# A change to a kernel

A Trainium2 kernel in raw Bass. Each change is traced through the code before it is run; then its result is given, and at the end why.

## The inputs

From the reference program:

~~~python
kernel_name = 'mk_gps_d1_gnn_r8_305a37'
~~~

The reference program's inputs, by name, type and shape:

~~~text
x: float32 [12500, 256]
src: int32 [200000]
dst: int32 [200000]
L0_gnn_weight: float32 [256, 256]
L0_gnn_attn_l: float32 [4, 64]
L0_gnn_attn_r: float32 [4, 64]
L0_mix_Wq: float32 [256, 256]
L0_mix_Wk: float32 [256, 256]
L0_mix_Wv: float32 [256, 256]
L0_mix_Wm: float32 [256, 256]
L0_mix_W1: float32 [512, 512]
L0_mix_W2: float32 [512, 256]
L0_mix_g1: float32 [256]
L0_mix_b1: float32 [256]
L0_mix_g2: float32 [256]
L0_mix_b2: float32 [256]
L0_ffn_sW1: float32 [256, 256]
L0_ffn_sb1: float32 [256]
L0_ffn_sW2: float32 [256, 128]
L0_ffn_sb2: float32 [128]
L0_ffn_sW3: float32 [128, 256]
L0_ffn_sb3: float32 [256]
L0_ffn_eW1: float32 [4, 256, 128]
L0_ffn_eb1: float32 [4, 128]
L0_ffn_eW2: float32 [4, 128, 64]
L0_ffn_eb2: float32 [4, 64]
L0_ffn_eW3: float32 [4, 64, 256]
L0_ffn_eb3: float32 [4, 256]
L0_ffn_gW: float32 [256, 4]
L0_ffn_gb: float32 [4]
~~~

## The kernel

This version passes the check below. Parts that the changes do not touch are left out, as marked.

~~~python
from contextlib import ExitStack
import concourse.bass as bass
from concourse import mybir
F32 = mybir.dt.float32
F32R = mybir.dt.float32r
I32 = mybir.dt.int32
ALU = mybir.AluOpType
ACT = mybir.ActivationFunctionType
AXX = mybir.AxisListType.X
N_NODES = 12500
C = 256
HEADS, HEAD_CH = 4, 64
# ... lines 13 to 17 left out
T = 4
GR = R * T
NG = -(-N_NODES // GR)
LAST_T = 2
LAST_R = (N_NODES - (NG - 1) * GR) // LAST_T
LAST_AT = (NG - 1) * GR
CK = C // P
BANK = 512
XT_W = C + HEADS
XA_W = XT_W + HEADS
# ... lines 28 to 34 stand in the diff
                              ("sW3", 1, 256), ("eW1", 8, 128), ("eW3", 2, 256)):
    W_AT[_name] = (W_TOTAL, _cols)
    W_TOTAL += _chunks * _cols
SEMAPHORES = (
    "base", "den", "den_rows", "dx", "e1_mm", "e1_relu", "e2_hi", "e2_lo", "e2_mm", "e2_relu", "e2g",
    "g_hi", "g_split", "gate_rows", "gates", "gath0", "gath1", "gb", "gnn", "gw", "h_lo", "h_mm", "h_relu", "hb_mm", "ident", "lg", "lg_mm", "lt_mm",
    "idx0", "idx1", "k_exp", "kden", "k_hi", "k_mm", "k_split", "kf", "kvT", "kv_mm", "kx", "kxT", "kxs", "kxt_mm", "mT",
    "mT_hi", "m_mm", "m_norm", "masks", "mt", "mv_m", "mv_x1", "mv_y", "mv_z", "out", "out_mm", "p1_act",
    "p1_dve", "p1_pe", "p1_pool", "q", "q_den", "q_exp", "q_min", "q_mm", "qz", "qz_hi", "rs_m", "rs_x1", "rs_y",
    "rs_z", "s1_lo", "s1_mm", "s1_relu", "s2_lo", "s2_mm", "s2_out", "s2_relu", "scaleT", "scale_t", "soft_exp", "soft_sub",
    "st0", "st1", "t", "tab0", "tab1", "tables", "top_exp", "w2", "w2_mean", "w_first", "w_hi", "w_later", "w_lo",
    "w_split1", "wk", "wk_split", "xT_free", "xl0", "xl1", "xo0", "xo1", "x0", "x1", "x1T", "x1T_hi", "x1t", "x_split", "xmid", "xn1", "xr_hi",
# ... lines 47 to 49 left out
def gps_layer(nc, A):
    ctx = ExitStack()
    with ctx:
        def sb(name, shape, dt=F32, stack=ctx):
            return stack.enter_context(nc.sbuf_tensor(name, shape, dt))
        S = {name: ctx.enter_context(nc.semaphore("s_" + name)) for name in SEMAPHORES}
# ... lines 56 to 63 left out
        def due(count):
            return not isinstance(count, int) or count > 0
# ... lines 66 to 111 left out
        LX, LM, LY, LZ = (0, 4), 1, 2, 3
# ... lines 113 to 120 left out
        row_n = sb("row_n", [R, T, C])
# ... lines 122 to 158 left out
        base = sb("base", [R, T, C])
        xmid = [sb(f"xmid{n}", [R, T, C]) for n in range(2)]
# ... lines 161 to 176 left out
        scaleT = sb("scaleT", [P, GR], F32R)
        mT_hi = sb("mT_hi", [P, CK, GR], F32R)
        mT_lo = sb("mT_lo", [P, CK, GR], F32R)
# ... lines 180 to 194 left out
        def colT(b, n=None, t=T):
            return psum[:, b, 0:t * R] if n is None else psum[:, b:b + n, 0:t * R]
# ... lines 197 to 202 left out
        def wslice(t, name, chunk, lo=0, n=None):
            at, cols = W_AT[name]
            at += chunk * cols + lo
            return t[:, at:at + (cols if n is None else n)]
# ... lines 207 to 244 left out
        def _(sp):
# ... lines 246 to 343 left out
            def phase2(i, par, a=True, c=True, more=True, next_xT=True):
                if next_xT:
                    sp.wait_ge(S["xT_free"], i)
                    load_xT(i + 1, 1 - par)
                if a and more:
                    sp.wait_ge(S[f"gath{par}"], 8 * dma16(i, par))
                    load_idx(sp, i + 2, par)
                if c:
                    if due(i - 1):
                        sp.wait_ge(S["out"], i - 1)
                    in_two(sp, out_rows[0][i - 2], flat(xmid[par]), f"st{par}")
                if a and more:
                    sp.wait_ge(S["t"], i + 1)
                    load_x(i + 2, par, "y")
                    load_rn(i + 2, par)
            sp.wait_ge(S["gath0"], 8 * dma16(0, 0))
            load_idx(sp, 2, 0)
            sp.wait_ge(S["xT_free"], 1)
# ... lines 362 to 368 left out
            steps(sp, phase2, 2, NG - 4)
            for i in range(NG - 4, NG - 2):
                phase2(i, i % 2)
            for i in range(NG - 2, NG + 1):
                phase2(i, i % 2, a=i < NG, more=False, next_xT=i + 1 < NG)
            for pair in range(2):
                cols = slice(pair * C, (pair + 1) * C)
                sp.wait_ge(S["t_out"], pair + 1)
                in_two(sp, out_rows[1][:, cols], flat(xmid[0])[:, cols], "st0", LAST_R)
# ... lines 378 to 380 left out
        def _(pe):
            def transposes(src, b, done, norm=None, before=0, t=T):
                for j in range(t):
                    if norm is not None:
                        pe.wait_ge(S[norm], before + j + 1)
                    for c in range(CK):
                        last = pe.transpose(psum[:, b + c, j * R:(j + 1) * R], src[:, j, c * P:(c + 1) * P],
                                            ident[0:R, 0:R])
                last.then_inc(S[done], 1)
# ... lines 390 to 427 left out
            def phase1(v, par, kx=True, more=True):
                p1_k(v, par)
                if more:
# ... lines 431 to 435 left out
            def hidden(name, chunk, o, b, x, n=CK, t=T):
                for c in range(n):
                    last = split_mm(pe, colT(b, t=t), (wslice(w_hi, name, chunk + c, o * P, P),
# ... lines 439 to 441 left out
            def p2_q(i, par, bank=6):
                pe.wait_ge(S[f"xl{par}"], 2 * dma16(i, par))
                for q in range(CK):
                    last = hidden("Wq", 0, q, bank + q, (xT_hi[par], xT_lo[par]), t=tiles(i))
                last.then_inc(S["q_mm"], 1)
# ... lines 447 to 453 left out
            def p2_expand(i, bank=6):
                pe.wait_ge(S["den_rows"], i + 1)
                for q in range(CK):
                    pe.matmul(colT(bank + q, t=tiles(i)), den_sel[:, q, :], rdenT[:, 0:tiles(i) * R], start=True,
# ... lines 458 to 467 left out
            def w1_part(half, o, b, x, t=T):
                for c in range(CK):
                    k = 2 * half + c
                    last = split_mm(pe, colT(b, t=t),
                                    (wslice(w_hi, "W1", k, o * P, P), wslice(w_lo, "W1", k, o * P, P)),
                                    (x[0][:, c, 0:t * R], x[1][:, c, 0:t * R]), k == 0, k == 3)
                return last
# ... lines 475 to 485 left out
            phase1(NG - 1, (NG - 1) % 2, more=False)
# ... lines 487 to 494 left out
            p2_q(0, 0, 2)
# ... lines 496 to 511 left out
            w1_part(0, 0, 4, (xT_hi[0], xT_lo[0]))
# ... lines 513 to 530 left out
                    for j in range(t):
                        last = pe.matmul(psum[j * QUAD:(j + 1) * QUAD, 1, 0:R], gate_w[:, c, :], tile(zf, c, j),
                                         start=c == 0, stop=c == CK - 1)
                last.then_inc(S["lg_mm"], 1)
            def second_experts(i, q, t=T):
                pe.wait_ge(S["e1_relu"], 4 * (i - 2) + 2 * q + 2)
                for m in range(2):
                    e = 2 * q + m
# ... lines 539 to 568 stand in the diff
                p2_logits(i)
                p2_den(i, Q_BANK)
                hidden("sW1", 0, 1, 0, zT).then_inc(S["s1_mm"], 1)
                pe.wait_ge(S["h_relu"], 4 * (i - 1) + 4)
                for e in range(EXPERTS):
                    if e == 1:
                        pe.wait_ge(S["s1_relu"], 2 * (i - 2) + 1)
                        pe.wait_ge(S["lg"], i - 1)
                        pe.transpose(psum[0:R, 5, 0:P], logitsT[:], ident[:]).then_inc(S["lt_mm"], 1)
                    hidden("eW1", 2 * e, 0, E1_BANKS[e], zT).then_inc(S["e1_mm"], 1)
# ... lines 579 to 588 left out
                pe.wait_ge(S["scaleT"], i - 1)
                pe.wait_ge(S["s2_out"], i - 1)
                for q in range(2):
                    last = pe.matmul(colT(4 + q), gate_sel[:, q, :], scaleT[:], start=True, stop=True)
# ... lines 593 to 595 left out
                w1_part(0, 0, 4, xT, tiles(i))
                w1_part(0, 1, 5, xT, tiles(i))
                pe.wait_ge(S["s2_lo"], i - 1)
                pe.wait_ge(S["e2_relu"], 2 * (i - 1))
                for j in range(T):
                    out = rowt(2, j)
                    pe.matmul(out, scaleT[:, j * R:(j + 1) * R], out_bias[:], start=True, stop=False)
# ... lines 603 to 626 left out
            def spread_gates(i, t=T):
                pe.wait_ge(S["scaleT"], i - 1)
                pe.wait_ge(S["s2_out"], i - 1)
                for q in range(2):
                    last = pe.matmul(colT(4 + q, t=t), gate_sel[:, q, :], scaleT[:, 0:t * R], start=True, stop=True)
                last.then_inc(S["gb"], 1)
            def out_shared(i, banks, lows, t=T):
                pe.wait_ge(S["t_s2"], lows)
                pe.wait_ge(S["e2_relu"], 2 * (i - 1))
                for j in range(t):
                    pe.matmul(psum[0:R, banks[j], 0:C], scaleT[:, j * R:(j + 1) * R], out_bias[:], start=True, stop=False)
# ... lines 638 to 644 left out
            def last_turn():
                i, xT_old, mT, t = NG, (xT_hi[1 - NG % 2], xT_lo[1 - NG % 2]), (mT_hi, mT_lo), LAST_T
                pe.wait_ge(S["y"], i - 1)
                transposes(row_n, 0, "mt", "m_norm", T * (i - 1), t)
                w1_part(0, 2, 6, xT_old, t)
                w1_part(0, 3, 7, xT_old, t)
                pe.wait_ge(S["mT"], i)
                for o in range(2):
                    w1_part(1, o, 4 + o, mT, t).then_inc(S["h_mm"], 1)
                transposes(row_z, 0, "zt", "z_norm", T * (i - 2))
                for o in range(2, 4):
                    w1_part(1, o, 4 + o, mT, t).then_inc(S["h_mm"], 1)
# ... lines 657 to 705 left out
            def turn0():
                p2_q(1, 1, 2)
                pe.wait_ge(S["g_split"], 1)
                p2_m(0)
                w1_part(0, 1, 5, (xT_hi[0], xT_lo[0]))
            def turn1():
                xT0, xT1, mT = (xT_hi[0], xT_lo[0]), (xT_hi[1], xT_lo[1]), (mT_hi, mT_lo)
                p2_den(1, 2)
                transposes(row_n, 0, "mt", "m_norm", 0)
                w1_part(0, 2, 6, xT0)
                w1_part(0, 3, 7, xT0).then_inc(S["xT_free"], 1)
                pe.wait_ge(S["mT"], 1)
                for o in range(2):
                    w1_part(1, o, 4 + o, mT).then_inc(S["h_mm"], 1)
                p2_expand(1, 2)
                for o in range(2, 4):
                    w1_part(1, o, 4 + o, mT).then_inc(S["h_mm"], 1)
                pe.wait_ge(S["h_relu"], 2)
                w1_part(0, 0, 4, xT1)
                w1_part(0, 1, 5, xT1)
                pe.wait_ge(S["h_relu"], 4)
                p2_m(1)
                pe.wait_ge(S["h_lo"], 2)
                for pair in range(2):
                    for j in (2 * pair, 2 * pair + 1):
                        for k in range(4):
# ... lines 732 to 742 stand in the diff
            end_turn()
        @block.scalar
        def _(act):
            def normalize(out, src, which, done, t=T):
                for j in range(t):
                    act.activation(out[:, j, :], src(j), ACT.Identity, bias=nm[which][:, j:j + 1],
                                   scale=rs[which][:, j:j + 1]).then_inc(S[done], 1)
            def p1_norm(v, par):
# ... lines 751 to 756 left out
            def p1_copyT(v, par):
# ... lines 758 to 763 left out
                act.activation(x1T_hi[par][:, :, 0:t * R], colT(0, 2, t), ACT.Copy).then_inc(S["x1T_hi"], 1)
            def phase1(v, par, more=2):
# ... lines 766 to 770 left out
                if more >= 1:
                    p1_copyT(v + 1, 1 - par)
                for pair in range(2):
# ... lines 774 to 779 left out
                    act.activation(als[par][:, to, :], psum[0:R, of, XT_W:XA_W], ACT.Copy)
                    act.activation(xts[par][:, to, :], psum[0:R, of, 0:XT_W], ACT.Copy).then_inc(S["xts"], 1)
                if more >= 2:
# ... lines 783 to 790 left out
            for v in range(NG - 3, NG):
                phase1(v, v % 2, more=NG - 1 - v)
# ... lines 793 to 802 left out
                act.activation(w_hi[:, lo:hi], w_raw[:, lo:hi], ACT.Copy).then_inc(S["w_hi"], 1)
            def p2_exp(i):
                act.wait_ge(S["q_min"], i + 1)
                n = tiles(i) * R
                act.activation(qf[:, :, 0:n], qf[:, :, 0:n], ACT.Exp).then_inc(S["q_exp"], 1)
            p2_exp(0)
            act.wait_ge(S["kxt_mm"], 1)
            act.activation(kxT[:], psum[:, 4:6, 0:C], ACT.Copy).then_inc(S["kxT"], 1)
            act.wait_ge(S["p1_pe"], 1)
            act.activation(g_hi[:], psum[:, 5, :].rearrange("p (q n) -> p q n", q=CK),
                           ACT.Copy).then_inc(S["g_hi"], 1)
            act.drain().then_inc(S["p1_act"], 1)
            def relu_split(out, hi, b, bias, count, mm, done, t=T):
                if due(count):
                    act.wait_ge(S[mm], count)
                act.activation(out[:, 0:t * R], colT(b, t=t), ACT.Relu, bias=bias)
                act.activation(hi[:, 0:t * R], colT(b, t=t), ACT.Relu, bias=bias).then_inc(S[done], 1)
            def copy_scales(i, t=T):
                act.wait_ge(S["scale_t"], i - 1)
                for j in range(t):
                    last = act.activation(scaleT[0:QUAD, j * R:(j + 1) * R], psum[j * QUAD:(j + 1) * QUAD, 5, 0:R],
                                          ACT.Copy)
                last.then_inc(S["scaleT"], 1)
            def expert(i, e, bank, t=T):
                act.wait_ge(S["e1_mm"], 4 * (i - 2) + e + 1)
                act.activation(e1[:, e, 0:t * R], colT(bank, t=t), ACT.Relu,
                               bias=e1_bias[:, e:e + 1]).then_inc(S["e1_relu"], 1)
            def soft_exp(i, a, c):
# ... lines 831 to 846 stand in the diff
                act.wait_ge(S["zT"], i - 1)
                act.activation(zf[:], colT(0, 2), ACT.Copy).then_inc(S["zf"], 1)
                act.wait_ge(S["h_lo"], 2 * (i - 1))
                for o in range(2, 4):
                    relu_split(relu[1][:, o - 2, :], h_hi[:, o, :], 4 + o, h_bias[:, o:o + 1],
                               4 * (i - 1) + o + 1, "h_mm", "h_relu")
                act.wait_ge(S["s2_lo"], i - 2)
                for o in range(2):
                    relu_split(relu[2][:, o, :], s1_hi[:, o, :], 5 if o == 0 else 0, s1_bias[:, o:o + 1],
                               2 * (i - 2) + o + 1, "s1_mm", "s1_relu")
                    if o == 0:
                        act.wait_ge(S["lg_mm"], i - 1)
                        act.activation(logitsT[:], psum[:, 1, 0:R], ACT.Copy).then_inc(S["lg"], 1)
                for e in range(EXPERTS):
                    expert(i, e, E1_BANKS[e])
                    if e == 2:
                        soft_exp(i, True, True)
                act.wait_ge(S["gates"], i - 1)
                act.activation(top_e[:], soft_e[:, 0, :, :], ACT.Exp).then_inc(S["top_exp"], 1)
                copy_scales(i)
                query_high(i)
                act.wait_ge(S["s1_lo"], i - 1)
                second_shared(i, 4)
                act.wait_ge(S["h_lo"], 2 * (i - 1) + 1)
                second_experts(i)
                message_rows(i)
            def s1_and_logits(i, t=T):
# ... lines 874 to 876 left out
                for o in range(2):
                    relu_split(relu[2][:, o, :], s1_hi[:, o, :], 5 if o == 0 else 0, s1_bias[:, o:o + 1],
                               2 * (i - 2) + o + 1, "s1_mm", "s1_relu", t)
                    if o == 0:
                        act.wait_ge(S["lg_mm"], i - 1)
                        act.activation(logitsT[:], psum[:, 1, 0:R], ACT.Copy).then_inc(S["lg"], 1)
# ... lines 883 to 885 left out
            def second_shared(i, bank=S2_BANK, t=T):
                act.wait_ge(S["s2_mm"], i - 1)
                n = t * R
                act.activation(relu[2][:, 0, 0:n], colT(bank, t=t), ACT.Relu,
                               bias=s2_bias[:, 0:1]).then_inc(S["s2_out"], 1)
                act.drain()
                act.activation(s2_hi[:, 0:n], relu[2][:, 0, 0:n], ACT.Copy).then_inc(S["s2_relu"], 1)
            def second_experts(i, t=T):
                n = t * R
                for q in range(2):
                    act.wait_ge(S["e2_mm"], 2 * (i - 2) + q + 1)
                    act.activation(relu[0][:, q, 0:n], colT(2 + q, t=t), ACT.Relu,
                                   bias=e2_bias[:, q:q + 1]).then_inc(S["e2_relu"], 1)
                for q in range(2):
                    act.wait_ge(S["e2g"], 2 * (i - 2) + q + 1)
                    act.activation(h_hi[:, q, 0:n], relu[0][:, q, 0:n], ACT.Copy).then_inc(S["e2_hi"], 1)
            def last_turn():
                i, par, t = NG, NG % 2, LAST_T
                act.wait_ge(S["mt"], i)
                act.activation(mT_hi[:, :, 0:t * R], colT(0, 2, t), ACT.Copy).then_inc(S["mT_hi"], 1)
                act.wait_ge(S["rs_z"], i - 1)
                act.wait_ge(S["zt"], i - 2)
                normalize(row_z, lambda j: xmid[par][:, j, :], LZ, "z_norm")
                act.wait_ge(S["e2_lo"], i - 2)
                for o in range(2):
                    relu_split(relu[0][:, o, :], h_hi[:, o, :], 4 + o, h_bias[:, o:o + 1],
                               4 * (i - 1) + o + 1, "h_mm", "h_relu", t)
                    if o == 0:
                        act.wait_ge(S["zt"], i - 1)
                        act.activation(z_hi[:], colT(0, 2), ACT.Copy).then_inc(S["z_hi"], 1)
                act.wait_ge(S["zT"], i - 1)
                act.activation(zf[:], colT(0, 2), ACT.Copy).then_inc(S["zf"], 1)
                act.wait_ge(S["h_lo"], 2 * (i - 1))
                for o in range(2, 4):
                    relu_split(relu[1][:, o - 2, :], h_hi[:, o, :], 4 + o, h_bias[:, o:o + 1],
                               4 * (i - 1) + o + 1, "h_mm", "h_relu", t)
                s1_and_logits(i)
                expert(i, 0, LAST_E1[0])
                soft_exp(i, False, True)
# ... lines 925 to 933 left out
            def end_turn():
# ... lines 935 to 937 left out
                normalize(row_z, lambda j: xmid[par][:, j, :], LZ, "z_norm", t)
                act.wait_ge(S["zt"], i - 1)
                act.activation(z_hi[:, :, 0:n], colT(0, 2, t), ACT.Copy).then_inc(S["z_hi"], 1)
                act.wait_ge(S["zT"], i - 1)
                act.activation(zf[:, :, 0:n], colT(0, 2, t), ACT.Copy).then_inc(S["zf"], 1)
                s1_and_logits(i, t)
                expert(i, 0, 1, t)
                soft_exp(i, False, True)
# ... lines 946 to 954 left out
            def query_high(i):
                for q in range(CK):
                    act.wait_ge(S["q_den"], 2 * i + q + 1)
                    n = tiles(i) * R
                    act.activation(z_hi[:, q, 0:n], qf[:, q, 0:n], ACT.Copy).then_inc(S["qz_hi"], 1)
            def message_rows(i):
                act.wait_ge(S["rs_m"], i + 1)
                t = tiles(i)
                normalize(row_n, lambda j: rowt(6, j, t), LM, "m_norm", t)
            def turn0():
                query_high(0)
                p2_exp(1)
                message_rows(0)
                soft_exp(0, True, False)
            def turn1():
                act.wait_ge(S["mt"], 1)
                leave_phase1(act)
                act.activation(mT_hi[:], colT(0, 2), ACT.Copy).then_inc(S["mT_hi"], 1)
                for o in range(4):
                    relu_split(relu[o // 2][:, o % 2, :], h_hi[:, o, :], 4 + o, h_bias[:, o:o + 1], o + 1,
                               "h_mm", "h_relu")
# ... lines 976 to 986 stand in the diff
            end_turn()
        @block.vector
        def _(dve):
            tt, ts, stt = dve.tensor_tensor, dve.tensor_scalar, dve.scalar_tensor_tensor
            def stats(which, tiles, src):
                for j in tiles:
                    dve.bn_stats(bn[which % 4][:, j, :], src(j))
            def aggregate(which, done):
                dve.drain()
                for j in range(T):
                    last = dve.bn_aggr(mv[which][:, j, :], bn[which % 4][:, j, :])
                last.then_inc(S[done], 1)
            def p1_stats(v, par):
# ... lines 1000 to 1004 left out
                stats(LX[par], range(tiles(v)), lambda j: xb[par][:, j, :])
                aggregate(LX[par], "mv_x1")
            def p1_lowT(v, par):
# ... lines 1008 to 1010 left out
                tt(x1T_lo[par][:, :, now], colT(0, 2, t), x1T_hi[par][:, :, now], ALU.subtract).then_inc(S["x1T"], 1)
            def phase1(v, par, more=2):
# ... lines 1013 to 1019 left out
                if more >= 2:
# ... lines 1021 to 1026 left out
                if more >= 1:
# ... lines 1028 to 1034 left out
            tt(wk_lo[:], wk_raw[:], wk_hi[:], ALU.subtract).then_inc(S["wk_split"], 1)
# ... lines 1036 to 1048 left out
            tt(wx_lo[:], wx_raw[:], wx_hi[:], ALU.subtract).then_inc(S["w_split1"], 1)
# ... lines 1050 to 1083 left out
            def second_parts(n):
                dve.wait_ge(S["w_hi"], n + 1)
                lo, hi = plain_parts[n]
                tt(w_lo[:, lo:hi], w_raw[:, lo:hi], w_hi[:, lo:hi], ALU.subtract).then_inc(S["w_lo"], 1)
                if n == 1:
                    for k in range(4):
                        stt(wslice(w_lo, "W2", k), wslice(w_raw, "W2", k), w2_nmean[:, k:k + 1],
                            wslice(w_hi, "W2", k), ALU.add, ALU.subtract)
            def feature_low(i, bank=6):
                dve.wait_ge(S["q_mm"], i + 1)
                if due(2 * i):
                    dve.wait_ge(S["qz_hi"], 2 * i)
                t = tiles(i)
                ts(qf[:, :, 0:t * R], colT(bank, 2, t), 0.0, None, ALU.min).then_inc(S["q_min"], 1)
            def feature_high(i, bank=6):
                dve.wait_ge(S["q_exp"], i + 1)
                t = tiles(i)
                now = qf[:, :, 0:t * R]
                stt(now, colT(bank, 2, t), 0.0, now, ALU.max, ALU.add).then_inc(S["q"], 1)
            for v in range(NG - 3, NG):
                phase1(v, v % 2, more=NG - 1 - v)
                if v == NG - 3:
                    small_constants()
                else:
                    second_parts(v - (NG - 3) - 1)
            feature_low(0, 2)
            dve.wait_ge(S["w_hi"], 3)
            for c in range(CK):
                stt(wslice(w_lo, "W1", 2 + c), wslice(w_raw, "W1", 2 + c), g1_col[:, c:c + 1],
                    wslice(w_hi, "W1", 2 + c), ALU.mult, ALU.subtract)
# ... lines 1114 to 1117 left out
            feature_high(0, 2)
# ... lines 1119 to 1126 left out
            def soft_chain_in(i, par, a, c):
                if a:
                    dve.wait_ge(S[f"gath{par}"], 8 * dma16(i, par))
                    tt(soft[:, 1, :, :], ag[par][:], xg[par][:, :, C:C + HEADS], ALU.add)
                    dve.drain()
                if c:
                    dve.wait_ge(S["lt_mm"], i - 1)
                    rows = psum[0:R, 5, 0:P].rearrange("p (j n) -> p j n", j=T)
                    tt(soft[:, 0, :, :], rows[:, :, 0:EXPERTS],
                       gb_bc[:].unsqueeze(1).broadcast_to([R, T, EXPERTS]), ALU.add)
                if a:
                    stt(soft[:, 1, :, :], soft[:, 1, :, :], 0.01, soft[:, 1, :, :], ALU.mult, ALU.max)
                s, m = soft_views(soft, a, c)
                dve.drain()
                dve.reduce_max(m, s, AXX)
                dve.drain()
                tt(s, s, m.unsqueeze(3).broadcast_to(s.shape), ALU.subtract).then_inc(S["soft_sub"], 1)
# ... lines 1144 to 1146 left out
            def soft_chain_out(i, a, c):
                s, m = soft_views(soft_e, a, c)
                dve.wait_ge(S["soft_exp"], i + 1)
                dve.reduce_sum(m, s, AXX)
                dve.drain()
                dve.reciprocal(m, m)
                dve.drain()
                last = tt(s, s, m.unsqueeze(3).broadcast_to(s.shape), ALU.mult)
                if c:
                    last.then_inc(S["gates"], 1)
                dve.drain()
# ... lines 1158 to 1168 left out
            def top_weights(i):
# ... lines 1170 to 1187 left out
                tt(scale_rows[:, :, at:at + EXPERTS], top_e[:], top_hi[:], ALU.subtract).then_inc(S["gate_rows"], 1)
# ... lines 1189 to 1204 left out
            def y_stats_end(i, t=T):
                if due(2 * i):
                    dve.wait_ge(S["w2"], 2 * i)
                stats(LY, pair_of(1, t), lambda j: rowt(0, j, t))
                aggregate(LY, "mv_y")
            def residual(v, par, tiles):
                if 0 in tiles:
                    if due(4 * dma16(v, par)):
                        dve.wait_ge(S[f"y{par}"], 4 * dma16(v, par))
                for j in tiles:
                    last = stt(base[:, j, :], xb[par][:, j, :], rn2[par][:, 0, j:j + 1], b2_bc[:], ALU.mult, ALU.add)
                if T - 1 in tiles:
                    last.then_inc(S["t"], 1)
            def graph_layer(v, par):
                dve.drain()
                if due(v):
                    dve.wait_ge(S["base"], v)
                for h in range(HEADS):
                    for j in range(tiles(v)):
                        part = xg[par][:, j, h * HEAD_CH:(h + 1) * HEAD_CH]
                        al = soft_e[:, 1, j, h:h + 1]
                        if h == 0:
                            last = ts(gnn[:, j, :], part, al, rn2[par][:, 1, j:j + 1], ALU.mult, ALU.add)
                        else:
                            last = stt(gnn[:, j, :], part, al, gnn[:, j, :], ALU.mult, ALU.add)
# ... lines 1230 to 1250 stand in the diff
                    if due(i - 1):
                        dve.wait_ge(S["z_hi"], i - 1)
# ... lines 1253 to 1259 stand in the diff
                    dve.wait_ge(S["s1_relu"], 2 * (i - 1))
                    tt(s1_lo[:], relu[2][:], s1_hi[:], ALU.subtract).then_inc(S["s1_lo"], 1)
                if a:
                    one_over_den(i, Q_BANK)
                if c:
                    soft_chain_in(i, par, a, c)
                    dve.drain()
                    compare(i)
                    soft_chain_out(i, a, c)
                    top_weights(i)
                if b:
                    if due(2 * i - 1):
                        dve.wait_ge(S["w2"], 2 * i - 1)
                    if due(i - 1):
                        dve.wait_ge(S["rs_y"], i - 1)
                    stats(LY, (0, 1), lambda j: rowt(0, j))
                if b and not c:
                    y_stats_end(i)
                if a:
                    t = tiles(i)
                    now = slice(0, t * R)
                    for q in range(CK):
                        dve.wait_ge(S["dx"], 2 * i + q + 1)
                        tt(qf[:, q, now], qf[:, q, now], colT(6 + q, t=t), ALU.mult).then_inc(S["q_den"], 1)
                    for q in range(CK):
                        dve.wait_ge(S["qz_hi"], 2 * i + q + 1)
                        last = tt(z_lo[:, q, now], qf[:, q, now], z_hi[:, q, now], ALU.subtract)
                    last.then_inc(S["qz"], 1)
                if b and c:
                    y_stats_end(i)
                if c:
# ... lines 1291 to 1294 left out
                    for q in range(2):
                        tt(relu[0][:, q, :], relu[0][:, q, :], colT(4 + q), ALU.mult).then_inc(S["e2g"], 1)
                if a:
                    if due(i):
                        dve.wait_ge(S["rs_m"], i)
                    for pair in range(2):
                        dve.wait_ge(S["m_mm"], 2 * i + pair + 1)
                        stats(LM, pair_of(pair, t), lambda j: rowt(6, j, t))
                    aggregate(LM, "mv_m")
                if c:
                    for q in range(2):
                        if due(2 * (i - 2) + q + 1):
                            dve.wait_ge(S["e2_hi"], 2 * (i - 2) + q + 1)
                        last = tt(h_lo[:, q, :], relu[0][:, q, :], h_hi[:, q, :], ALU.subtract)
                    last.then_inc(S["e2_lo"], 1)
                if b:
                    if due(i):
                        dve.wait_ge(S["rs_y"], i)
                    if due(2 * dma16(i - 3, 1 - par)):
                        dve.wait_ge(S[f"st{1 - par}"], 2 * dma16(i - 3, 1 - par))
                    for j in range(T):
                        last = stt(xmid[1 - par][:, j, :], rowt(0, j), rs[LY][:, j:j + 1], g2_bc[:],
# ... lines 1317 to 1321 left out
                    tt(xmid[1 - par][:], xmid[1 - par][:], base[:], ALU.add).then_inc(S["xmid"], 1)
# ... lines 1323 to 1325 left out
                    stats(LZ, range(T), lambda j: xmid[1 - par][:, j, :])
                    aggregate(LZ, "mv_z")
                if a and not c:
                    dve.drain()
                    soft_chain_in(i, par, a, c)
                    soft_chain_out(i, a, c)
                if c:
                    if due(i - 1):
                        dve.wait_ge(S["out_mm"], i - 1)
                    tt(xmid[par][:], xmid[par][:], rows4(2), ALU.add).then_inc(S["out"], 1)
            def gated(i, t=T):
                now = slice(0, t * R)
                dve.wait_ge(S["gb"], i - 1)
                for q in range(2):
                    dve.wait_ge(S["e2_relu"], 2 * (i - 2) + q + 1)
                    tt(relu[0][:, q, now], relu[0][:, q, now], colT(4 + q, t=t), ALU.mult).then_inc(S["e2g"], 1)
                for q in range(2):
                    dve.wait_ge(S["e2_hi"], 2 * (i - 2) + q + 1)
                    last = tt(h_lo[:, q, now], relu[0][:, q, now], h_hi[:, q, now], ALU.subtract)
                last.then_inc(S["e2_lo"], 1)
            def s2_low(i, t=T):
                now = slice(0, t * R)
                dve.wait_ge(S["s2_relu"], i - 1)
                tt(s2_lo[:, now], relu[2][:, 0, now], s2_hi[:, now], ALU.subtract).then_inc(S["t_s2"], 1)
            def z_low(i, t=T):
                now = slice(0, t * R)
                dve.wait_ge(S["z_hi"], i - 1)
                tt(z_lo[:, :, now], colT(0, 2, t), z_hi[:, :, now], ALU.subtract).then_inc(S["zT"], 1)
            def last_turn():
                i, par, t = NG, NG % 2, LAST_T
                now = slice(0, t * R)
                to = xmid[1 - par]
                residual(i - 1, 1 - par, (0,))
                dve.wait_ge(S["mT_hi"], i)
                tt(mT_lo[:, :, now], colT(0, 2, t), mT_hi[:, :, now], ALU.subtract).then_inc(S["mT"], 1)
                graph_layer(i - 1, 1 - par)
                z_low(i)
                residual(i - 1, 1 - par, (1,))
# ... lines 1364 to 1366 left out
                soft_chain_in(i, par, False, True)
                dve.drain()
                compare(i)
                soft_chain_out(i, False, True)
                top_weights(i)
                dve.wait_ge(S["w2"], 2 * i - 1)
                dve.wait_ge(S["rs_y"], i - 1)
                stats(LY, pair_of(0, t), lambda j: rowt(0, j, t))
                y_stats_end(i, t)
                dve.wait_ge(S["rs_y"], i)
                dve.wait_ge(S[f"st{1 - par}"], 2 * dma16(i - 3, 1 - par))
                for j in range(t):
                    last = stt(to[:, j, :], rowt(0, j, t), rs[LY][:, j:j + 1], g2_bc[:], ALU.mult, ALU.mult)
# ... lines 1380 to 1384 left out
                stats(LZ, range(t), lambda j: to[:, j, :])
                aggregate(LZ, "mv_z")
                s2_low(i)
                gated(i)
            def end_turn():
# ... lines 1390 to 1393 left out
                for pair in range(2):
                    at, b = xmid[1 - par][:, 2 * pair:2 * pair + 2, :], LAST_OUT[2 * pair]
                    last = tt(at, at, psum[0:R, b:b + 2, 0:C], ALU.add)
                last.then_inc(S["out"], 1)
                soft_chain_in(i, par, False, True)
# ... lines 1399 to 1401 left out
                tt(s1_lo[:, :, now], relu[2][:, :, now], s1_hi[:, :, now], ALU.subtract).then_inc(S["t_s1"], 1)
                soft_chain_out(i, False, True)
# ... lines 1404 to 1406 left out
                for j in range(t):
                    at = xmid[par][:, j, :]
                    dve.wait_ge(S["out_mm"], i - 2 + j + 1)
                    tt(at, at, psum[0:R, END_OUT[j], 0:C], ALU.add).then_inc(S["t_out"], 1)
            def over_den(i, bank):
                for q in range(CK):
                    dve.wait_ge(S["dx"], 2 * i + q + 1)
                    tt(qf[:, q, :], qf[:, q, :], colT(bank + q), ALU.mult).then_inc(S["q_den"], 1)
            def query_low(i):
                for q in range(CK):
                    dve.wait_ge(S["qz_hi"], 2 * i + q + 1)
                    last = tt(z_lo[:, q, :], qf[:, q, :], z_hi[:, q, :], ALU.subtract)
                last.then_inc(S["qz"], 1)
            def message_stats(i):
                if due(i):
                    dve.wait_ge(S["rs_m"], i)
                for pair in range(2):
                    dve.wait_ge(S["m_mm"], 2 * i + pair + 1)
                    stats(LM, (2 * pair, 2 * pair + 1), lambda j: rowt(6, j))
                aggregate(LM, "mv_m")
            def turn0():
# ... lines 1428 to 1433 left out
                tt(g_lo[:], psum[:, 5, :].rearrange("p (q n) -> p q n", q=CK), g_hi[:],
                   ALU.subtract).then_inc(S["g_split"], 1)
                query_low(0)
                dve.drain()
                feature_low(1, 2)
                message_stats(0)
                feature_high(1, 2)
                dve.drain().then_inc(S["p1_dve"], 1)
                soft_chain_in(0, 0, True, False)
            def turn1():
                one_over_den(1, 2)
                leave_phase1(dve)
# ... lines 1446 to 1478 stand in the diff
            end_turn()
        @block.gpsimd
        def _(pool):
            ptt, pts = pool.tensor_tensor, pool.tensor_scalar
            def rstd(which, mvs, count, done, plus_one=None):
                if due(count):
                    pool.wait_ge(S[mvs], count)
                ptt(veps[which][:], mv[which][:, :, 1], eps[:], ALU.add)
                pts(nmean[which][:], mv[which][:, :, 0], -1.0, None, ALU.mult)
                pool.drain()
                ptt(rs[which][:], veps[which][:], neg_half[:], ALU.pow)
                pool.drain()
                if plus_one is not None:
                    pts(plus_one, rs[which][:], 1.0, None, ALU.add)
                ptt(nm[which][:], nmean[which][:], rs[which][:], ALU.mult).then_inc(S[done], 1)
# ... lines 1494 to 1499 left out
            rstd(LX[0], "mv_x1", 1, "rs_x1", plus_one=rn1[0][:, 0, :])
# ... lines 1501 to 1508 left out
            def p1_rstd(v, par):
# ... lines 1510 to 1513 left out
                rstd(LX[par], "mv_x1", v + 1, "rs_x1", plus_one=rn1[par][:, 0, :])
            def phase1(v, par, more=True):
# ... lines 1516 to 1518 left out
                ptt(xr_lo[par][:, :, 0:C], xn1[par][:], xr_hi[par][:, :, 0:C], ALU.subtract).then_inc(S["x_split"], 1)
                if more:
                    p1_rstd(v + 2, par)
                pool.wait_ge(S["k_hi"], v + 1)
                ptt(k_lo[par][:], kf[par][:], k_hi[par][:], ALU.subtract).then_inc(S["k_split"], 1)
# ... lines 1524 to 1536 left out
            for v in range(NG - 3, NG):
                phase1(v, v % 2, more=v + 2 < NG)
            pool.drain().then_inc(S["p1_pool"], 1)
            def gathers(par, tiles):
                for j in tiles:
                    pool.indirect_dma_start(xg[par][:, j, :], None, table_xt.ap(), bass.IndirectOffsetOnAxis(
                        idx[par][:, 1, j:j + 1], 0)).then_inc(S[f"gath{par}"], 16)
                    pool.indirect_dma_start(ag[par][:, j, :], None, table_al.ap(), bass.IndirectOffsetOnAxis(
                        idx[par][:, 0, j:j + 1], 0)).then_inc(S[f"gath{par}"], 16)
            def low(out, src, hi, done):
                ptt(out, src, hi, ALU.subtract).then_inc(S[done], 1)
            def phase2(i, par, a=True, b=True, c=True, more=True, seam=False):
                ahead = a and more and b
                if a:
                    gathers(par, (2, 3))
                if b:
                    for n in range(2):
                        if due(4 * (i - 1) + 2 * n + 2):
                            pool.wait_ge(S["h_relu"], 4 * (i - 1) + 2 * n + 2)
                        low(h_lo[:, 2 * n:2 * n + 2, :], relu[n][:], h_hi[:, 2 * n:2 * n + 2, :], "h_lo")
                if c and not seam:
                    if due(2 * (i - 1)):
                        pool.wait_ge(S["s1_relu"], 2 * (i - 1))
                    low(s1_lo[:], relu[2][:], s1_hi[:], "s1_lo")
                if b:
                    if due(i):
                        pool.wait_ge(S["t"], i)
                    if due(i):
                        pool.wait_ge(S["gnn"], i)
                    if ahead:
                        pool.wait_ge(S[f"idx{1 - par}"], 2 * dma16(i + 1, 1 - par))
                    if not seam:
                        bv = base[:].rearrange("p j (h d) -> p j h d", h=HEADS)
                        ptt(bv, bv, gnn[:].unsqueeze(2).broadcast_to([R, T, HEADS, HEAD_CH]),
                            ALU.add).then_inc(S["base"], 1)
                    if ahead:
                        gathers(1 - par, (0, 1))
                if c:
                    if due(i - 1):
                        pool.wait_ge(S["s2_relu"], i - 1)
                    low(s2_lo[:], relu[2][:, 0, :], s2_hi[:], "s2_lo")
                if b:
                    if due(i - 1):
                        pool.wait_ge(S["y"], i - 1)
                    rstd(LY, "mv_y", i, "rs_y")
                if a:
                    if due(T * i):
                        pool.wait_ge(S["m_norm"], T * i)
                    rstd(LM, "mv_m", i + 1, "rs_m")
                if b:
                    if due(T * (i - 1)):
                        pool.wait_ge(S["z_norm"], T * (i - 1))
                    rstd(LZ, "mv_z", i, "rs_z")
            def last_turn():
# ... lines 1591 to 1597 left out
                rstd(LY, "mv_y", i, "rs_y")
                pool.wait_ge(S["z_norm"], T * (i - 1))
                rstd(LZ, "mv_z", i, "rs_z")
            def turn0():
                pool.wait_ge(S["tables"], 1)
                pool.wait_ge(S["idx0"], 2 * dma16(0, 0))
                gathers(0, range(T))
                pool.wait_ge(S["idx1"], 2 * dma16(1, 1))
                gathers(1, (0, 1))
                rstd(LM, "mv_m", 1, "rs_m")
                gathers(1, (2, 3))
            def turn1():
                for n in range(2):
                    pool.wait_ge(S["h_relu"], 2 * n + 2)
# ... lines 1612 to 1623 stand in the diff
            steps(pool, phase2, 3, NG - 1)
            phase2(NG - 1, (NG - 1) % 2, more=False)
            last_turn()
_INS = ["x", "src", "dst", "L0_gnn_weight", "L0_gnn_attn_l", "L0_gnn_attn_r", "L0_mix_Wq", "L0_mix_Wk", "L0_mix_Wv",
        "L0_mix_Wm", "L0_mix_W1", "L0_mix_W2", "L0_mix_g1", "L0_mix_b1", "L0_mix_g2", "L0_mix_b2", "L0_ffn_sW1",
        "L0_ffn_sb1", "L0_ffn_sW2", "L0_ffn_sb2", "L0_ffn_sW3", "L0_ffn_sb3", "L0_ffn_eW1", "L0_ffn_eb1",
        "L0_ffn_eW2", "L0_ffn_eb2", "L0_ffn_eW3", "L0_ffn_eb3", "L0_ffn_gW", "L0_ffn_gb"]
def kernel(**inputs):
# ... lines 1632 to 1644 left out
~~~

## The check

Each version is built for the chip and then run in the instruction-level simulator with its race detector on. The run must end, and the outputs must be finite and agree with the reference within bounds. A version can fail by a data race, a semaphore race, a deadlock, NaN or inf, wrong values, a read of memory that it has not written, or a refusal by the build. The simulator fills memory that was never written with NaN and refuses most reads of bytes that still belong to an earlier tile.

## Change 1, to the kernel above

~~~diff
--- before.py
+++ after.py
@@ -28,7 +28,7 @@
 KX_W = C + 2
 QUAD = 32
 PARTS = (0, 8, 16)
-E1_BANKS, Q_BANK = (4, 6, 7, 1), 2
+E1_BANKS, Q_BANK, MT2_BANK = (4, 6, 7, 1), 2, 2
 LAST_E1, LAST_OUT, END_OUT, S2_BANK = (6, 2, 3, 4), (6, 7, 2, 3), (0, 1, 6, 7), 7
 W_AT, W_TOTAL = {}, 0
 for _name, _chunks, _cols in (("Wq", 2, 256), ("W1", 4, 512), ("W2", 4, 256), ("sW1", 2, 256), ("sW2", 2, 128),
@@ -539,30 +539,25 @@
                     last = pe.matmul(psum[m * HEAD_CH:(m + 1) * HEAD_CH, 2 + q, 0:t * R], second_w[:, e, :],
                                      e1[:, e, 0:t * R], start=True, stop=True)
                 last.then_inc(S["e2_mm"], 1)
-            def phase2(i, par, own_q=True, x_ahead=False):
+            def phase2(i, par, second=False):
                 xT, mT, zT = (xT_hi[par], xT_lo[par]), (mT_hi, mT_lo), (z_hi, z_lo)
                 xT_old = (xT_hi[1 - par], xT_lo[1 - par])
-                def hidden_of_old_x():
-                    if x_ahead:
-                        pe.wait_ge(S["m_norm"], T * i)
-                    w1_part(0, 2, 6, xT_old)
-                    w1_part(0, 3, 7, xT_old).then_inc(S["xT_free"], 1)
-                if x_ahead:
-                    hidden_of_old_x()
-                pe.wait_ge(S["y"], i - 1)
-                transposes(row_n, 0, "mt", "m_norm", T * (i - 1))
-                if not x_ahead:
-                    hidden_of_old_x()
-                if own_q:
+                if not second:
+                    pe.wait_ge(S["y"], i - 1)
+                transposes(row_n, MT2_BANK if second else 0, "mt", "m_norm", T * (i - 1))
+                w1_part(0, 2, 6, xT_old)
+                w1_part(0, 3, 7, xT_old).then_inc(S["xT_free"], 1)
+                if second:
+                    pe.wait_ge(S["mT"], i)
+                else:
                     pe.wait_ge(S["out"], i - 2)
-                    p2_q(i, par, Q_BANK)
+                p2_q(i, par, Q_BANK)
                 pe.wait_ge(S["mT"], i)
-                for o in range(4 if x_ahead else 2):
+                for o in range(2):
                     w1_part(1, o, 4 + o, mT).then_inc(S["h_mm"], 1)
                 transposes(row_z, 0, "zt", "z_norm", T * (i - 2))
-                if not x_ahead:
-                    for o in range(2, 4):
-                        w1_part(1, o, 4 + o, mT).then_inc(S["h_mm"], 1)
+                for o in range(2, 4):
+                    w1_part(1, o, 4 + o, mT).then_inc(S["h_mm"], 1)
                 pe.wait_ge(S["zT"], i - 1)
                 pe.wait_ge(S["h_relu"], 4 * (i - 1) + 2)
                 hidden("sW1", 0, 0, 5, zT).then_inc(S["s1_mm"], 1)
@@ -732,11 +727,9 @@
                             last = split_mm(pe, rowt(0, j), (tile(h_hi, k, j), tile(h_lo, k, j)),
                                             (wslice(w_hi, "W2", k), wslice(w_lo, "W2", k)), k == 0, k == 3)
                     last.then_inc(S["w2"], 1)
-                pe.wait_ge(S["q_den"], 4)
-                p2_q(2, 0, 2)
             turn0()
             turn1()
-            phase2(2, 0, own_q=False, x_ahead=True)
+            phase2(2, 0, second=True)
             steps(pe, phase2, 3, NG - 1)
             phase2(NG - 1, (NG - 1) % 2)
             last_turn()
@@ -831,16 +824,17 @@
                 act.wait_ge(S["soft_sub"], i + 1)
                 part = slice(0 if c else 1, 2 if a else 1)
                 act.activation(soft_e[:, part, :, :], soft[:, part, :, :], ACT.Exp).then_inc(S["soft_exp"], 1)
-            def phase2(i, par, own_q=True):
+            def phase2(i, par, second=False):
                 act.wait_ge(S["mt"], i)
-                act.activation(mT_hi[:], colT(0, 2), ACT.Copy).then_inc(S["mT_hi"], 1)
+                act.activation(mT_hi[:], colT(MT2_BANK if second else 0, 2), ACT.Copy).then_inc(S["mT_hi"], 1)
+                if second:
+                    soft_exp(1, True, False)
                 act.wait_ge(S["rs_z"], i - 1)
                 act.wait_ge(S["zt"], i - 2)
                 normalize(row_z, lambda j: xmid[par][:, j, :], LZ, "z_norm")
                 act.wait_ge(S["e2_lo"], i - 2)
                 relu_split(relu[0][:, 0, :], h_hi[:, 0, :], 4, h_bias[:, 0:1], 4 * (i - 1) + 1, "h_mm", "h_relu")
-                if own_q:
-                    p2_exp(i)
+                p2_exp(i)
                 act.wait_ge(S["zt"], i - 1)
                 act.activation(z_hi[:], colT(0, 2), ACT.Copy).then_inc(S["z_hi"], 1)
                 relu_split(relu[0][:, 1, :], h_hi[:, 1, :], 5, h_bias[:, 1:2], 4 * (i - 1) + 2, "h_mm", "h_relu")
@@ -976,11 +970,9 @@
                     if o == 1:
                         query_high(1)
                 message_rows(1)
-                soft_exp(1, True, False)
-                p2_exp(2)
             turn0()
             turn1()
-            phase2(2, 0, own_q=False)
+            phase2(2, 0, second=True)
             steps(act, phase2, 3, NG - 1)
             phase2(NG - 1, (NG - 1) % 2)
             last_turn()
@@ -1230,21 +1222,15 @@
                     if h == HEADS - 1:
                         last.then_inc(S["gnn"], 1)
                     dve.drain()
-            def phase2(i, par, a=True, b=True, c=True, more=True, q_at=None):
-                if b and q_at is None:
+            def phase2(i, par, a=True, b=True, c=True, more=True, second=False):
+                if b:
                     residual(i - 1, 1 - par, (0,))
+                if b and not second:
+                    dve.wait_ge(S["mT_hi"], i)
+                    tt(mT_lo[:], colT(0, 2), mT_hi[:], ALU.subtract).then_inc(S["mT"], 1)
                 if b:
-                    if due(i):
-                        dve.wait_ge(S["mT_hi"], i)
-                    tt(mT_lo[:], colT(0, 2), mT_hi[:], ALU.subtract).then_inc(S["mT"], 1)
-                    if q_at is not None:
-                        dve.drain()
-                        stats(LZ, range(T), lambda j: xmid[par][:, j, :])
-                        aggregate(LZ, "mv_z")
-                        feature_high(i, q_at)
-                        residual(i - 1, 1 - par, (0,))
                     graph_layer(i - 1, 1 - par)
-                if a and q_at is None:
+                if a:
                     feature_low(i, Q_BANK)
                     feature_high(i, Q_BANK)
                 if c:
@@ -1253,7 +1239,7 @@
                     tt(z_lo[:], colT(0, 2), z_hi[:], ALU.subtract).then_inc(S["zT"], 1)
                 if b:
                     residual(i - 1, 1 - par, (1, 2, 3))
-                if q_at is not None:
+                if second:
                     dve.drain()
                     bv = base[:].rearrange("p j (h d) -> p j h d", h=HEADS)
                     tt(bv, bv, gnn[:].unsqueeze(2).broadcast_to([R, T, HEADS, HEAD_CH]), ALU.add).then_inc(S["base"], 1)
@@ -1446,33 +1432,37 @@
                 dve.wait_ge(S["mT_hi"], 1)
                 tt(mT_lo[:], colT(0, 2), mT_hi[:], ALU.subtract).then_inc(S["mT"], 1)
                 soft_chain_out(0, True, False)
-                second_parts(2)
+                graph_layer(0, 0)
                 over_den(1, 2)
                 query_low(1)
-                graph_layer(0, 0)
+                second_parts(2)
                 message_stats(1)
                 residual(0, 0, range(T))
                 dve.wait_ge(S["w2"], 1)
                 stats(LY, (0, 1), lambda j: rowt(0, j))
-                soft_chain_in(1, 1, True, False)
-                y_stats_end(1)
                 bv = base[:].rearrange("p j (h d) -> p j h d", h=HEADS)
                 tt(bv, bv, gnn[:].unsqueeze(2).broadcast_to([R, T, HEADS, HEAD_CH]), ALU.add).then_inc(S["base"], 1)
-                soft_chain_out(1, True, False)
-                feature_low(2, 2)
-                dve.memset(scaleT[:].bitcast(F32), 0.0)
+                y_stats_end(1)
+                dve.wait_ge(S["mT_hi"], 2)
+                tt(mT_lo[:], colT(MT2_BANK, 2), mT_hi[:], ALU.subtract).then_inc(S["mT"], 1)
                 dve.wait_ge(S["rs_y"], 1)
                 for j in range(T):
                     last = stt(xmid[0][:, j, :], rowt(0, j), rs[LY][:, j:j + 1], g2_bc[:], ALU.mult, ALU.mult)
                 last.then_inc(S["y"], 1)
                 dve.drain()
                 tt(xmid[0][:], xmid[0][:], base[:], ALU.add).then_inc(S["xmid"], 1)
+                dve.drain()
+                stats(LZ, range(T), lambda j: xmid[0][:, j, :])
+                aggregate(LZ, "mv_z")
+                soft_chain_in(1, 1, True, False)
+                dve.memset(scaleT[:].bitcast(F32), 0.0)
+                soft_chain_out(1, True, False)
             one_over_den(0)
             turn0()
             turn1()
             dve.wait_ge(S["masks"], 1)
             dve.wait_ge(S["gw"], 16)
-            phase2(2, 0, q_at=2)
+            phase2(2, 0, second=True)
             steps(dve, phase2, 3, NG - 1)
             phase2(NG - 1, (NG - 1) % 2, more=False)
             last_turn()
@@ -1612,12 +1602,12 @@
                     low(h_lo[:, 2 * n:2 * n + 2, :], relu[n][:], h_hi[:, 2 * n:2 * n + 2, :], "h_lo")
                 pool.wait_ge(S["m_norm"], T)
                 rstd(LM, "mv_m", 2, "rs_m")
-                rstd(LY, "mv_y", 1, "rs_y")
                 pool.wait_ge(S["gnn"], 1)
                 pool.wait_ge(S["idx0"], 2 * dma16(2, 0))
                 gathers(0, (0,))
+                rstd(LY, "mv_y", 1, "rs_y")
+                gathers(0, (1,))
                 rstd(LZ, "mv_z", 1, "rs_z")
-                gathers(0, (1,))
             turn0()
             turn1()
             phase2(2, 0, seam=True)
~~~

### Trace

1. Hunks in order.
   - Constants: adds `MT2_BANK` = 2.
   - PE `phase2`: drops `x_ahead`/`own_q` and adds `second`. For i=2 the mt transposes go to banks 2,3 with no `y` wait, and `p2_q` runs after a wait on `mT`.
   - PE `turn1`: drops the wait `q_den` 4 and `p2_q(2, 0, 2)`.
   - ACT: `mT_hi` for i=2 is read from banks 2,3; `soft_exp(1)` and `p2_exp(2)` move into `phase2`.
   - DVE `phase2`: the mT subtract is skipped when `second`, and the LZ stats leave.
   - DVE `turn1`: `graph_layer`, `second_parts(2)`, the base add, the mT subtract, the LZ stats, `soft_chain_in/out(1)` and the `scaleT` memset are reordered.
   - Pool `turn1`: gathers and `rstd(LY)` swap places.

2. Are banks 2,3 free when PE transposes there?
   - Their last content is `p2_expand(1, 2)`, read by DVE `over_den(1, 2)`, which increments `q_den` to 3 and 4.
   - ACT `query_high(1)` waits on those values before `message_rows(1)`, in the same queue.
   - PE's `transposes(row_n, MT2_BANK ..., "m_norm", 4)` waits for `m_norm` 5 to 8, which `message_rows(1)` gives. The removed `q_den` wait is covered by that chain.

3. Are banks 6,7 free for `w1_part(0, 2, 6, xT_old)`?
   - They hold the messages of turn 1.
   - DVE stats precede `mv_m` 2, then `rs_m` 2, then the normalize that gives `m_norm` 8. PE has waited for 8, so every reader is done.

4. Who reads mt in banks 2,3 before `p2_q(2, 0, Q_BANK)` overwrites it?
   - ACT waits `mt` 2, copies, and increments `mT_hi` to 2. DVE waits `mT_hi` 2, reads `colT(MT2_BANK, 2)`, and increments `mT` to 2.
   - PE waits `mT` 2 before `p2_q`. ACT and DVE reads of these banks are also kept apart by `mT_hi`.
   - Overwriting `mT_hi` and `mT_lo` is safe: `mt` 2 follows turn 1's matmuls, and PE matmuls complete in program order.

5. Without the `y` wait, can `transposes(row_z, 0, ...)` overwrite W2's rows in banks 0,1?
   - It waits `z_norm` 1 to 4. ACT gives these after `rs_z` 1, which Pool gives after `mv_z` 1.
   - DVE gives `mv_z` after the `stt` reading `rowt(0, j)`, with drains between. That closes it.

6. Does the new order deadlock?
   - DVE reaches `wait mT_hi 2` after `message_stats(1)` and `y_stats_end(1)`. The latter needs `w2` 2, and PE needs `h_lo` 2 from Pool, which comes before any Pool wait on DVE's later work.
   - ACT gives `mT_hi` 2 before `soft_exp(1)` waits `soft_sub` 2.
   - Pool waits `gnn` 1, now given earlier, then `mv_y` 1, already given, so `rs_y` 1 comes. Then `mv_z` 1 gives `rs_z` 1.
   - `soft_sub` 2 comes after `mv_z`, then `soft_exp` 2, and DVE's `soft_chain_out(1)` ends.
   - In `phase2(2)`, `q_mm` 3 comes from PE after `mT` 2; `q_min` 3, `q_exp` 3 and `z_hi` 1 follow. No cycle appears.

7. Do the semaphore counts agree?
   - `mT`: 1 in turn 1, 2 from the new line, and none in `phase2(2)` because of `if b and not second`; the steady turn i=3 gives 3.
   - `mv_z`: 1 in turn 1. `base`: 1 in turn 1, 2 in the seam.
   - `h_mm`: 4 in turn 1, then 5, 6, 7, 8.

8. `graph_layer(0, 0)` runs earlier.
   - It needs `soft_e` from `soft_chain_out(0)`, which ends in `dve.drain()`.
   - The wait covering `rn2[0]` before it is in left-out lines; the old position also came before `residual`'s `y0` wait.
   - Pool's gather into `xg[0]` still waits `gnn` 1, after the reads.

9. `second_parts(2)` is later.
   - It waits `w_hi` 3, already met in program order. Its place precedes the DVE increment of `mT` 2 and of `zT`, and PE waits on those before `hidden("sW1", ...)`.
   - Whether `w_raw` shares bytes with another buffer is in left-out lines.

10. `soft_e` and `soft` reuse: ACT's `soft_exp(1)` overwrites `soft_e[:, 1]` after `soft_sub` 2, which DVE gives after `graph_layer(0, 0)` has read it. `scaleT` is zeroed well before `copy_scales(2)`, which waits on a `scale_t` that depends on later DVE work.

11. What stands between `residual(0, 0, range(T))` and the moved base add on DVE? The new sequence is:
   - `residual(0, 0, range(T))`: four `stt` writes to `base[:, j, :]`, the last incrementing `t`;
   - `dve.wait_ge(S["w2"], 1)`;
   - `stats(LY, (0, 1), ...)`: two `bn_stats` from PSUM into `bn[2]`, no drain;
   - `tt(bv, bv, gnn...)`: reads and rewrites all of `base`.

   Formerly `soft_chain_in(1, 1, True, False)`, with several `dve.drain()` calls, and `y_stats_end(1)`, whose `aggregate` drains, stood between. Both now come after the add.

12. Does the `w2` wait order it? PE's `w2` 1 follows `h_lo` 2 and the W2 matmuls; nothing in that printed path waits on `t`. So no semaphore carries the residual's completion back to DVE. The last drain before it is inside `message_stats(1)`'s `aggregate`, ahead of the writes.

13. Does in-order issue suffice? The Trainium skill's VectorE page says the per-op pipeline flush does not make a same-engine read-after-write safe, and that a semaphore is needed in the general treatment. It also says one intervening DVE op removed the stale read when measured, so silicon may give right values here because two `bn_stats` intervene. That is an observation of staleness, not an ordering edge.

    The kernel itself puts drains where other ops intervene: `graph_layer` drains per head though other tiles' ops stand between, and the seam has `if second: dve.drain()` before the same base add after `residual(..., (1, 2, 3))`. A detector that asks for a drain or a wait finds neither here.

14. Are the other new neighbours on DVE drained?
   - The `xmid[0]` `stt` is followed by `dve.drain()` before the add, and another drain before LZ stats.
   - `base` into the `xmid` add: `y_stats_end(1)` and the explicit drain intervene.
   - `gnn` into the base add: `graph_layer` ends in a drain.
   - `phase2(2)`'s `residual(1, 1, (0,))` comes after many drains.

   Only the base add lacks one.

15. Forecast: banks, counts and progress hold on the printed lines. The fault expected first is an unordered read-after-write on `base` in DVE `turn1`, between `residual(0, 0, ...)` and the moved `tt(bv, bv, ...)`, reported as a data race. It does not depend on schedule, since the program holds no drain or wait there. The remaining doubt is whether the detector accepts the two intervening instructions as enough.

Verdict before the run: it fails with a data race (chance of passing: 17 in 100).

### Result

The version failed with a data race.

~~~text
RaceCondition: Single-core race (core 0)
READ(base) without proper synchronization with prior op WRITE(base) which is DVE instruction #437, but this READ is only synchronized with DVE instructions through #432.
Prior Instruction I-4479 : DVE TensorScalarPtr wait:S[s_y0]>=64 out=[dt.float32@base_set:[[1024, 128], [1, 256]]] in=[dt.float32@xb0_set:[[1024, 128], [1, 256]], dt.float32@rn2_0_set:[[8, 128], [1, 1]], dt.float32@b2_bc_set:[[256, 128], [1, 256]]] op0=AluOpType.mult reverse0=False op1=AluOpType.add reverse1=False apply_transpose=False is_tensor_scalar_addr=False is_scalar_tensor_tensor=True is_tensor_tensor_scan=False negate_second_output=False 
Current Instruction I-4486 : DVE TensorTensor out=[dt.float32@base_set:[[1024, 128], [1, 1024]]] in=[dt.float32@base_set:[[1024, 128], [1, 1024]], dt.float32@gnn_set:[[256, 128], [64, 4], [0, 4], [1, 64]]] op=AluOpType.add  update:S[s_base]++1
~~~

## Trying a fix

Steps 11 to 13 found this fault. The WRITE(base) that is DVE instruction #437 is the `stt` of `residual(0, 0, range(T))`, with the `s_y0` wait. The READ(base), updating `s_base`, is the moved `tt(bv, bv, ...)`, synchronized only through #432. A DVE drain must separate them.

~~~diff
--- before.py
+++ after.py
@@ -1441,4 +1441,5 @@
                 dve.wait_ge(S["w2"], 1)
                 stats(LY, (0, 1), lambda j: rowt(0, j))
+                dve.drain()
                 bv = base[:].rearrange("p j (h d) -> p j h d", h=HEADS)
                 tt(bv, bv, gnn[:].unsqueeze(2).broadcast_to([R, T, HEADS, HEAD_CH]), ALU.add).then_inc(S["base"], 1)
~~~

The drain completes all four `stt` writes to `base` before the add reads and rewrites it, while the add keeps its early place. It changes no count or buffer and waits on no other engine, so it brings no deadlock. The later `aggregate` and drain still order the `xmid` add. The remaining risk is a second fault hidden behind this one, such as the later `second_parts(2)` or the new bank order; the printed chains there hold. Chance of passing: 88 in 100.

The patched version passed the check.

The run confirms that one drain before the base add clears the race and that no second fault fails the check; the patched version was not run on a chip. The patch cures the fault and keeps the reordering. The cause's "A DVE drain must separate them" is too strong: a wait tied to those writes would also do.

## Why change 1 failed

The deciding rule comes from the message: a DVE read must be synchronized with the earlier DVE write of the same bytes. A drain after the write, or a wait tied to it, gives that. Before the change, the drains in `soft_chain_in(1, 1, True, False)` and `y_stats_end(1)` gave that order. Harm on a chip is unclear: the skill's measurement that one intervening DVE op removes the stale read is no guarantee.

The trace in hindsight. Steps 11 and 12 decided it and hold: they list what remains between the residual and the base add, and place the last drain in `message_stats(1)`. Steps 13 and 15 say that no wait stands there, but the `w2` wait that step 11 lists does; as step 12 shows, it is not tied to these writes. The result settles step 15's doubt: the checker does not accept two intervening `bn_stats` as order. Step 14's claim that only this add lacks a drain fits the patched version, which adds just one. Steps 8 and 9 leaned on left-out lines for `rn2` and `w_raw`; step 9 also assumed what `second_parts(2)` covers, and step 10 who feeds `scale_t`. The patched version keeps those orders and passes, in the simulator only.

To carry over. When a reordering on the Vector queue moves a block out from between a write and a later access of the same buffer, list the drains inside the moved helpers. Then check that a drain, or a wait tied to that write, still stands between the two.
